# Reordered TensorE issue sequence in the causal-attention loop body: transposes of x and of the normalised output, row turning for routing, score units, value products and the V projection

A Trainium2 kernel in raw Bass, reviewed for correctness before it was run.

## The reference

~~~python
import numpy as np
import jax
import jax.numpy as jnp
def _softmax(x, axis=-1):
    return jax.nn.softmax(x, axis=axis)
def _gelu(x):
    return jax.nn.gelu(x, approximate=True)
def _silu(x):
    return jax.nn.silu(x)
def _sigmoid(x):
    return jax.nn.sigmoid(x)
def _layernorm(x, axis=-1, eps=1e-05):
    m = jnp.mean(x, axis=axis, keepdims=True)
    v = jnp.var(x, axis=axis, keepdims=True)
    return (x - m) / jnp.sqrt(v + eps)
def _scatter_add(tgt, idx, src, axis=0):
    return tgt.at[idx].add(src)
def _segment_sum(src, seg, n):
    return jax.ops.segment_sum(src, seg, n)
kernel_name = 'mk_seq_preln_d2_jaxref_r8_4b84d8'
def setup_inputs(seed: int=0):
    np.random.seed(seed)
    _w = jnp.asarray
    def _L0_attn_setup():
        import jax, jax.numpy as jnp
        import numpy as np
        B, S, D, H = (2, 256, 128, 16)
        DH = D // H
        key = jax.random.key(seed)
        ks = jax.random.split(key, 5)
        scale = 1.0 / np.sqrt(D)
        return {'in_features': jax.random.normal(ks[0], (B, S, D), jnp.float32), 'Wq': jax.random.normal(ks[1], (D, D), jnp.float32) * scale, 'Wk': jax.random.normal(ks[2], (D, D), jnp.float32) * scale, 'Wv': jax.random.normal(ks[3], (D, D), jnp.float32) * scale, 'Wo': jax.random.normal(ks[4], (D, D), jnp.float32) * scale}
    _L0_attn_in = _L0_attn_setup()
    def _L0_ffn_setup():
        import jax, jax.numpy as jnp
        import numpy as np
        NEG_INF = -1e+30
        def _moe_forward(x, router_w, router_b, w1, b1, w2, b2, top_k=2):
            B, S, D = x.shape
            E = router_w.shape[1]
            logits = jnp.einsum('bsd,de->bse', x, router_w) + router_b
            top_vals, top_idx = jax.lax.top_k(logits, top_k)
            keep = jax.nn.one_hot(top_idx, E, dtype=logits.dtype).sum(-2) > 0
            sparse_logits = jnp.where(keep, logits, NEG_INF)
            gating = jax.nn.softmax(sparse_logits, axis=-1)
            xf = x.reshape(-1, D)
            gf = gating.reshape(-1, E)
            h = jax.nn.relu(jnp.einsum('td,edh->eth', xf, w1) + b1[:, None, :])
            y = jnp.einsum('eth,ehd->etd', h, w2) + b2[:, None, :]
            out = jnp.einsum('etd,te->td', y, gf)
            return out.reshape(B, S, D)
        key = jax.random.key(seed)
        ks = jax.random.split(key, 5)
        B, S, D, E, H = (2, 256, 128, 8, 512)
        scale = 0.02
        return {'x': jax.random.normal(ks[0], (B, S, D), dtype=jnp.float32), 'router_w': jax.random.normal(ks[1], (D, E), dtype=jnp.float32) * scale, 'router_b': jnp.zeros((E,), dtype=jnp.float32), 'w1': jax.random.normal(ks[2], (E, D, H), dtype=jnp.float32) * scale, 'b1': jnp.zeros((E, H), dtype=jnp.float32), 'w2': jax.random.normal(ks[3], (E, H, D), dtype=jnp.float32) * scale, 'b2': jnp.zeros((E, D), dtype=jnp.float32)}
    _L0_ffn_in = _L0_ffn_setup()
    def _L1_attn_setup():
        import jax, jax.numpy as jnp
        import numpy as np
        import math
        B, N, E, D = (4, 1024, 128, 64)
        key = jax.random.key(seed)
        kx, kq, kk, kv, ko = jax.random.split(key, 5)
        x = jax.random.normal(kx, (B, N, E), dtype=jnp.float32)
        wq = jnp.sign(jax.random.normal(kq, (D, E), dtype=jnp.float32)) / math.sqrt(E)
        wk = jnp.sign(jax.random.normal(kk, (D, E), dtype=jnp.float32)) / math.sqrt(E)
        wv = jnp.sign(jax.random.normal(kv, (D, E), dtype=jnp.float32)) / math.sqrt(E)
        wo = jnp.sign(jax.random.normal(ko, (E, D), dtype=jnp.float32)) / math.sqrt(D)
        return {'x': x, 'wq': wq, 'wk': wk, 'wv': wv, 'wo': wo}
    _L1_attn_in = _L1_attn_setup()
    def _L1_ffn_setup():
        import jax, jax.numpy as jnp
        import numpy as np
        D_MODEL = 128
        MLP_DIM = 512
        N_EXPERTS = 8
        B, T = (4, 128)
        key = jax.random.key(seed)
        ks = jax.random.split(key, 7)
        scale_in = (1.0 / D_MODEL) ** 0.5
        scale_out = (1.0 / MLP_DIM) ** 0.5
        bound_g = (1.0 / D_MODEL) ** 0.5
        w_gate = jax.random.uniform(ks[0], (D_MODEL, N_EXPERTS), minval=-bound_g, maxval=bound_g, dtype=jnp.float32)
        b_gate = jax.random.uniform(ks[1], (N_EXPERTS,), minval=-bound_g, maxval=bound_g, dtype=jnp.float32)
        W1 = jax.random.uniform(ks[2], (N_EXPERTS, D_MODEL, MLP_DIM), minval=-scale_in, maxval=scale_in, dtype=jnp.float32)
        b1 = jnp.zeros((N_EXPERTS, MLP_DIM), dtype=jnp.float32)
        W2 = jax.random.uniform(ks[3], (N_EXPERTS, MLP_DIM, D_MODEL), minval=-scale_out, maxval=scale_out, dtype=jnp.float32)
        b2 = jnp.zeros((N_EXPERTS, D_MODEL), dtype=jnp.float32)
        x = jax.random.normal(ks[4], (B, T, D_MODEL), dtype=jnp.float32)
        return {'x': x, 'w_gate': w_gate, 'b_gate': b_gate, 'W1': W1, 'b1': b1, 'W2': W2, 'b2': b2}
    _L1_ffn_in = _L1_ffn_setup()
    _d = {'L0_attn_in_features': _L0_attn_in['in_features'], 'L0_attn_Wq': _L0_attn_in['Wq'], 'L0_attn_Wk': _L0_attn_in['Wk'], 'L0_attn_Wv': _L0_attn_in['Wv'], 'L0_attn_Wo': _L0_attn_in['Wo'], 'L0_ffn_router_w': _L0_ffn_in['router_w'], 'L0_ffn_router_b': _L0_ffn_in['router_b'], 'L0_ffn_w1': _L0_ffn_in['w1'], 'L0_ffn_b1': _L0_ffn_in['b1'], 'L0_ffn_w2': _L0_ffn_in['w2'], 'L0_ffn_b2': _L0_ffn_in['b2'], 'L1_attn_wq': _L1_attn_in['wq'], 'L1_attn_wk': _L1_attn_in['wk'], 'L1_attn_wv': _L1_attn_in['wv'], 'L1_attn_wo': _L1_attn_in['wo'], 'L1_ffn_w_gate': _L1_ffn_in['w_gate'], 'L1_ffn_b_gate': _L1_ffn_in['b_gate'], 'L1_ffn_W1': _L1_ffn_in['W1'], 'L1_ffn_b1': _L1_ffn_in['b1'], 'L1_ffn_W2': _L1_ffn_in['W2'], 'L1_ffn_b2': _L1_ffn_in['b2']}
    _x0 = _d['L0_attn_in_features']
    _d['L0_attn_in_features'] = jax.random.normal(jax.random.fold_in(jax.random.key(seed), 1), (16, 256, 128), dtype=_x0.dtype)
    del _x0
    return _d
def reference(L0_attn_in_features, L0_attn_Wq, L0_attn_Wk, L0_attn_Wv, L0_attn_Wo, L0_ffn_router_w, L0_ffn_router_b, L0_ffn_w1, L0_ffn_b1, L0_ffn_w2, L0_ffn_b2, L1_attn_wq, L1_attn_wk, L1_attn_wv, L1_attn_wo, L1_ffn_w_gate, L1_ffn_b_gate, L1_ffn_W1, L1_ffn_b1, L1_ffn_W2, L1_ffn_b2):
    def _L0_attn_ref(in_features, Wq, Wk, Wv, Wo):
        import jax, jax.numpy as jnp
        import numpy as np
        B, S, D, H = (2, 256, 128, 16)
        DH = D // H
        seq_len = in_features.shape[-2]
        q = in_features @ Wq.T
        k = in_features @ Wk.T
        v = in_features @ Wv.T
        def split(x):
            return jnp.moveaxis(x.reshape(*x.shape[:-1], H, DH), -3, -2)
        q, k, v = (split(q), split(k), split(v))
        scores = jnp.einsum('...hqd,...hkd->...hqk', q, k) / np.sqrt(DH)
        causal = jnp.triu(jnp.ones((seq_len, seq_len), bool), k=1)
        scores = jnp.where(causal, jnp.float32(-1000000000.0), scores)
        weights = jax.nn.softmax(scores, axis=-1)
        out = jnp.einsum('...hqk,...hkd->...hqd', weights, v)
        out = jnp.moveaxis(out, -3, -2).reshape(*in_features.shape[:-1], D)
        return out @ Wo.T
    def _L0_ffn_ref(x, router_w, router_b, w1, b1, w2, b2):
        import jax, jax.numpy as jnp
        import numpy as np
        NEG_INF = -1e+30
        def _moe_forward(x, router_w, router_b, w1, b1, w2, b2, top_k=2):
            B, S, D = x.shape
            E = router_w.shape[1]
            logits = jnp.einsum('bsd,de->bse', x, router_w) + router_b
            top_vals, top_idx = jax.lax.top_k(logits, top_k)
            keep = jax.nn.one_hot(top_idx, E, dtype=logits.dtype).sum(-2) > 0
            sparse_logits = jnp.where(keep, logits, NEG_INF)
            gating = jax.nn.softmax(sparse_logits, axis=-1)
            xf = x.reshape(-1, D)
            gf = gating.reshape(-1, E)
            h = jax.nn.relu(jnp.einsum('td,edh->eth', xf, w1) + b1[:, None, :])
            y = jnp.einsum('eth,ehd->etd', h, w2) + b2[:, None, :]
            out = jnp.einsum('etd,te->td', y, gf)
            return out.reshape(B, S, D)
        return _moe_forward(x, router_w, router_b, w1, b1, w2, b2, top_k=2)
    def _L1_attn_ref(x, wq, wk, wv, wo):
        import jax, jax.numpy as jnp
        import numpy as np
        import math
        B, N, E, D = (4, 1024, 128, 64)
        Q = jnp.einsum('bne,de->bnd', x, wq)
        K = jnp.einsum('bne,de->bnd', x, wk)
        V = jnp.einsum('bne,de->bnd', x, wv)
        energy = jnp.einsum('bnd,bne->bde', K, V)
        context = jnp.einsum('bnd,bde->bne', Q, energy)
        context = context * jnp.asarray(math.sqrt(3.0 / D), dtype=context.dtype)
        out = jnp.einsum('bnd,ed->bne', context, wo)
        return out
    def _L1_ffn_ref(x, w_gate, b_gate, W1, b1, W2, b2):
        import jax, jax.numpy as jnp
        import numpy as np
        D_MODEL = 128
        MLP_DIM = 512
        N_EXPERTS = 8
        B, T = (4, 128)
        b, t, d = x.shape
        x_flat = x.reshape(b * t, d)
        logits = x_flat @ w_gate + b_gate
        probs = jax.nn.softmax(logits, axis=-1)
        route_p = jnp.max(probs, axis=-1)
        route_idx = jnp.argmax(probs, axis=-1)
        h = jnp.einsum('nd,edm->enm', x_flat, W1) + b1[:, None, :]
        h = jax.nn.relu(h)
        y = jnp.einsum('enm,emd->end', h, W2) + b2[:, None, :]
        n = b * t
        out = y[route_idx, jnp.arange(n)] * route_p[:, None]
        return out.reshape(b, t, d)
    x = L0_attn_in_features
    x = x + _L0_attn_ref(_layernorm(x, axis=-1), L0_attn_Wq, L0_attn_Wk, L0_attn_Wv, L0_attn_Wo)
    x = x + _L0_ffn_ref(_layernorm(x, axis=-1), L0_ffn_router_w, L0_ffn_router_b, L0_ffn_w1, L0_ffn_b1, L0_ffn_w2, L0_ffn_b2)
    x = x + _L1_attn_ref(_layernorm(x, axis=-1), L1_attn_wq, L1_attn_wk, L1_attn_wv, L1_attn_wo)
    x = x + _L1_ffn_ref(_layernorm(x, axis=-1), L1_ffn_w_gate, L1_ffn_b_gate, L1_ffn_W1, L1_ffn_b1, L1_ffn_W2, L1_ffn_b2)
    return x
_drawn_inputs = setup_inputs
def setup_inputs(seed=0):
    import zlib
    import numpy as np
    out = dict(_drawn_inputs(seed))
    spreads = {'L0_ffn_router_b': (0.0, 0.1),
     'L0_ffn_b1': (0.0, 0.1),
     'L0_ffn_b2': (0.0, 0.1),
     'L1_ffn_b1': (0.0, 0.8),
     'L1_ffn_b2': (0.0, 2.0)}
    factors = {'L1_ffn_w_gate': 8.0, 'L1_ffn_b_gate': 8.0, 'L1_ffn_W1': 8.0, 'L1_ffn_W2': 8.0}
    for name, (base, spread) in spreads.items():
        noise = np.random.default_rng([zlib.crc32(name.encode()), seed]).standard_normal(out[name].shape)
        drawn = base * np.exp(spread * noise) if base else spread * noise
        out[name] = jnp.asarray(drawn.astype(out[name].dtype))
    for name, factor in factors.items():
        out[name] = (out[name] * factor).astype(out[name].dtype)
    return out
~~~

## The kernel before

This version passed the check below.

Parts that the change does not touch are left out, as marked.

~~~python
import concourse.bass as bass
from concourse import mybir
from concourse.alu_op_type import AluOpType as ALU
from contextlib import ExitStack
F32 = mybir.dt.float32
BF16 = mybir.dt.bfloat16
I32 = mybir.dt.int32
ACT = mybir.ActivationFunctionType
AX = mybir.AxisListType
P = 128
NSEQ, S, D = 16, 256, 128
TPS = S // P
NT = NSEQ * TPS
H, DH = 16, 8
NQ = H // 4
EPS = 1e-5
NPART = 3
E = 8
ROUTED = ((0, 6), (6, 8), (14, 8))
LATE = 22
HANDED = 4
YRING = 8
KS = NPART * NPART * DH
KM = KS + NPART
MASKED = -1e30
# ... lines 26 to 37 left out
def causal_attention(nc, t, dram, scratch):
    NU = 12
    NB = 4
    LEAD = 3
    EARLY = LEAD * TPS
    WR, LD = 1, NPART + NPART * NPART
    x, mean, rstd = t["x"], t["mean"], t["rstd"]
    with ExitStack() as ctx:
        def sb(name, shape, dt):
            return ctx.enter_context(nc.sbuf_tensor(name, shape, dt))
        def sem(name):
            return ctx.enter_context(nc.semaphore(name))
# ... lines 50 to 72 left out
        max_ps = ctx.enter_context(nc.psum_tensor("max_ps", [P, 2, 512], F32))
        sc_ps = ctx.enter_context(nc.psum_tensor("sc_ps", [P, 3, 512], F32))
        av_ps = ctx.enter_context(nc.psum_tensor("av_ps", [P, 512], F32))
        mix_ps = ctx.enter_context(nc.psum_tensor("mix_ps", [P, 2, 512], F32))
# ... lines 77 to 105 left out
        def bank_of(c):
            return 1 - c % 2 if isinstance(c, int) and c < LEAD else 1
        def v_bank(c):
            return 0 if isinstance(c, int) and c == 0 else 1
# ... lines 110 to 128 left out
        def run(eng, body, prologue, tail):
            prologue()
            for b in range(NSEQ):
                body(b, b % NB, s1=b + LEAD < NSEQ, s2=b + 1 < NSEQ, s4=b > 0)
            tail(NSEQ - 1, (NSEQ - 1) % NB)
        @block.tensor
        def _(pe):
            def transpose_x(c, r, normed):
                pe.wait_ge(xn_ready, c + 1)
                if counts(normed):
                    pe.wait_ge(on_ready, normed * 2)
                if isinstance(c, int) and c == 0:
                    pe.wait_ge(ident_ready, 2)
                before = c - 1 if isinstance(c, int) and c < LEAD else c
                if counts(before):
                    pe.wait_ge(resid_ready, before)
                for s in range(TPS):
                    last = nc.tensor.transpose(mix_ps[:, bank_of(c), s * P:(s + 1) * P], xn[:, s, :], ident[:])
                last.then_inc(xnT_done, 1)
            def turn_rows(b, g, h, pair):
                first, n = half(g, h)
                i = first + 2 * pair
                if 2 * pair >= n:
                    return
                bank = 1 - pair
                pe.wait_ge(r_xr_ready, i + 2)
                pe.wait_ge(on_ready, 2 * b)
                if bank == 1:
                    pe.wait_ge(resid_ready, min(b + LEAD, NSEQ))
                for k in range(2):
                    last = nc.tensor.transpose(mix_ps[:, bank, S + k * P:S + (k + 1) * P], rxr[:, i + k, 0, 0:D], ident[:])
                last.then_inc(r_xrT_done, 1)
            def turned(b):
                g, at = stage(b)
                return sum(half(g, at == "C")) // 2 if at in ("B", "C") else 0
            def logits(b, g, h):
                first, n = half(g, h)
                pe.wait_ge(r_xrT_ready, turned(b))
                pe.wait_ge(consts_loaded, 16 * 10)
                for k in range(n):
                    last = nc.tensor.matmul(mix_ps[:, 0, k * E:(k + 1) * E], rxrT[h][:, k * P:(k + 1) * P], t["wr0"][:],
                                            start=True, stop=True)
                last.then_inc(r_lg_done, 1)
            def rank(g):
                J = 2 * ROUTED[g][1]
                pe.wait_ge(r_picked, g + 1)
                out = mix_ps[:, 0, 0:(J + 1) * E].rearrange("p (j e) -> p j e", e=E)
                nc.tensor.matmul(out.rearrange("p j e -> p (j e)"), t["before"][:], rpick[:, 0:J + 1, :].rearrange("p j e -> p (j e)"),
                                 start=True, stop=False, skip_group_check=True)
                for j in range(J):
                    last = nc.tensor.matmul(out[:, j + 1:J + 1, :], t["onesb"][:],
                                            rpick[:, j:j + 1, :].to_broadcast([P, J - j, E]), start=False, stop=(j == J - 1),
                                            skip_group_check=True)
                last.then_inc(r_ranked, 1)
            def project_qk(c, r):
                g, at = stage(c - LEAD)
                if at in ("B", "C"):
                    pe.wait_ge(r_xrT_ready, half(g, at == "C")[0] // 2 + 1)
                pe.wait_ge(xnT_ready, c + 1)
                if isinstance(c, int) and c == 0:
                    pe.wait_ge(wqk_loaded, 32)
                nc.tensor.matmul(mix_ps[:, bank_of(c), 0:S], t["wq0"][:], xnT[r][:], start=True, stop=True)
                nc.tensor.matmul(mix_ps[:, bank_of(c), S:2 * S], t["wk0"][:], xnT[r][:], start=True, stop=True).then_inc(qk_done, 1)
            def project_v(c, r, normed, projected):
                if turned(c - 1):
                    pe.wait_ge(r_xrT_ready, turned(c - 1))
                pe.wait_ge(xnT_ready, c + 1)
                pe.wait_ge(resid_ready, projected)
                if counts(normed):
                    pe.wait_ge(on_ready, normed * 2)
                if isinstance(c, int) and c == 0:
                    pe.wait_ge(wvo_loaded, 32)
                for s in range(TPS):
                    last = nc.tensor.matmul(mix_ps[:, v_bank(c), s * P:(s + 1) * P], xnT[r][:, s * P:(s + 1) * P],
                                            t["wv0"][:], start=True, stop=True)
                last.then_inc(v_done, 1)
            def unit(c, r, k):
                if k == 0:
                    pe.wait_ge(stack_loaded[r], transfers(c, r, NB, LD))
                if k == 1 and counts(c):
                    pe.wait_ge(mT_ready, c)
                if counts(c * NU + k - 1):
                    pe.wait_ge(unit_reduced, c * NU + k - 1)
                s, h0, n = unit_heads(k)
                keys = P * (s + 1)
                bank = max_ps[:, (k + 1) % 2, :].rearrange("p (h k) -> p h k", k=keys)
                nc.tensor.matmul(bank[:, :, keys - P:keys], identb[:], t["mask_qk"][:, 0:n, :],
                                 start=True, stop=False, skip_group_check=True)
                for j in range(n):
                    last = nc.tensor.matmul(bank[:, j, :], qst[r][0:KS, h0 + j, s * P:(s + 1) * P],
                                            kst[r][0:KS, h0 + j, 0:keys], start=False, stop=True, skip_group_check=True)
                last.then_inc(unit_done, 1)
            def transpose_max(c):
                pe.wait_ge(mparts_ready, c + 1)
                out = max_ps[:, 0, :].bitcast(BF16)
                for s in range(TPS):
                    last = nc.tensor.transpose(out[:, s * P:(s + 1) * P], mpad[:, s, :], identb[:])
                last.then_inc(mT_done, 1)
            def scores(c, r, u):
                if u == 0:
                    pe.wait_ge(stack_loaded[r], transfers(c, r, NB, LD))
                    pe.wait_ge(mrows_loaded, (c + 1) * 16)
                    if c == 0:
                        pe.wait_ge(ones_loaded, 16 * NB)
                if counts(c * NQ + u):
                    pe.wait_ge(probs_ready, c * NQ + u)
                for bk in range(3):
                    keys = slice(0, P) if bk < 2 else slice(P, S)
                    if bk < 2:
                        for n in range(2):
                            h = head_of(u, 2 * bk + n)
                            last = nc.tensor.matmul(sc_ps[:, bk, n * S:(n + 1) * S], kst[r][0:KM, h, keys],
                                                    qst[r][0:KM, h, :], start=True, stop=True)
                    else:
                        for n in range(4):
                            last = nc.tensor.matmul(sc_ps[:, 2, n * P:(n + 1) * P], kst[r][0:KM, head_of(u, n), keys],
                                                    qst[r][0:KM, head_of(u, n), P:S], start=True, stop=True)
                last.then_inc(scores_done, 1)
            def values(c, r, u):
                if u == 0:
                    pe.wait_ge(v_ready, 2 * (c + 1))
                pe.wait_ge(probs_causal, c * NQ + u + 1)
                if u == 0 and counts(c):
                    pe.wait_ge(oT_ready, c)
                col = (u // 2) * S
                for j in range(4):
                    nc.tensor.matmul(av_ps[32 * j:32 * j + 32, col:col + S], vaug[r % 2][:, 0, head_of(u, j), :], pT[u][:, j * S:(j + 1) * S],
                                     start=(u % 2 == 0), stop=False, tile_position=(0, 32 * j), skip_group_check=True)
                for j in range(4):
                    last = nc.tensor.matmul(av_ps[32 * j:32 * j + 32, col + P:col + S], vaug[r % 2][:, 1, head_of(u, j), :],
                                            pT[u][:, 4 * S + j * P:4 * S + (j + 1) * P], start=False, stop=(u % 2 == 1),
                                            tile_position=(0, 32 * j), skip_group_check=True)
                last.then_inc(av_done, 1)
            def transpose_o(c, r):
                pe.wait_ge(oT_ready, c + 1)
                if counts(c):
                    pe.wait_ge(x_added, c)
                pe.wait_ge(v_ready, t_v(c) * 2)
                for s in range(TPS):
                    for u in range(NQ // 2):
                        last = nc.tensor.transpose(mix_ps[:, s, u * P:(u + 1) * P], oT[r % 2][:, u, s * P:(s + 1) * P], ident[:])
                last.then_inc(o_done, 1)
            def t_v(c):
                return c + 2 if not isinstance(c, int) else min(c + 2, NSEQ)
            def transpose_on(c):
                pe.wait_ge(on_ready, 2 * (c + 1))
                for s in range(TPS):
                    last = nc.tensor.transpose(mix_ps[:, 0, s * P:(s + 1) * P], on[:, s, :], ident[:])
                last.then_inc(onT_done, 1)
            def project_out(c):
                if turned(c + 1):
                    pe.wait_ge(r_xrT_ready, turned(c + 1))
                pe.wait_ge(onT_ready, c + 1)
                for s in range(TPS):
                    last = nc.tensor.matmul(mix_ps[:, 0, S + s * P:S + (s + 1) * P], onT[:, s * P:(s + 1) * P],
                                            t["wo0"][:], start=True, stop=True)
                last.then_inc(out_done, 1)
            def prologue():
                transpose_x(0, 0, 0)
                transpose_x(1, 1, 0)
                project_qk(0, 0)
                project_qk(1, 1)
                transpose_x(2, 2, 0)
                project_qk(2, 2)
                project_v(0, 0, 0, 2)
                pe.wait_ge(ident_ready, 3)
                for k in range(NU):
                    unit(0, 0, k)
                transpose_max(0)
            def body(b, r, s1=True, s2=True, s4=True):
                before, after, later = (r - 1) % NB, (r + 1) % NB, (r + LEAD) % NB
                projected = b + LEAD + 1 if s1 else NSEQ
                g, at = stage(b)
                def next_units(*ks):
                    if s2:
                        for k in ks:
                            unit(b + 1, after, k)
                if s4:
                    values(b - 1, before, 3)
                    transpose_max(b)
                next_units(0, 1)
                if s4:
                    transpose_o(b - 1, before)
                next_units(2, 3)
                scores(b, r, 0)
                next_units(4)
                if at == "B":
                    turn_rows(b, g, 0, 0)
                if at == "C":
                    turn_rows(b, g, 1, 0)
                if s1:
                    transpose_x(b + LEAD, later, b)
                if at == "B":
                    turn_rows(b, g, 0, 1)
                if at == "C":
                    turn_rows(b, g, 1, 1)
                if s4:
                    transpose_on(b - 1)
                next_units(5)
                scores(b, r, 1)
                next_units(6)
                if s1:
                    project_qk(b + LEAD, later)
                next_units(7)
                scores(b, r, 2)
                values(b, r, 0)
                next_units(8)
                values(b, r, 1)
                scores(b, r, 3)
                next_units(9, 10)
                if s4:
                    project_out(b - 1)
                if at == "B":
                    logits(b, g, 0)
                if at == "C":
                    logits(b, g, 1)
                if at == "D":
                    rank(g)
                next_units(11)
                values(b, r, 2)
                if s2:
                    project_v(b + 1, after, b, projected)
            def tail(b, r):
                values(b, r, 3)
                transpose_o(b, r)
                transpose_on(b)
                project_out(b)
            run(pe, body, prologue, tail)
        @block.scalar
        def _(act):
            def copy_xT(c, r):
                act.wait_ge(xnT_done, c + 1)
                if counts(c - NB + 1):
                    act.wait_ge(v_done, c - NB + 1)
                if counts(c - NB + 1):
                    act.wait_ge(qk_done, c - NB + 1)
                nc.scalar.copy(xnT[r][:], mix_ps[:, bank_of(c), 0:S]).then_inc(xnT_ready, 1)
            def first_part(c, r):
                act.wait_ge(qk_done, c + 1)
                if counts(c - 1):
                    act.wait_ge(parts_stored[r % 2], transfers(c - 2, r % 2, 2, WR))
                nc.scalar.copy(parts[r % 2][:, :, 0, :], mix_ps[:, bank_of(c), :].rearrange("p (w s) -> p w s", w=2)).then_inc(part1_ready, 1)
            def copy_mT(c, r):
                act.wait_ge(mT_done, c + 1)
                if counts(c * 16):
                    act.wait_ge(mrows_loaded, c * 16)
                nc.scalar.copy(mT[:], max_ps[:, 0, :].bitcast(BF16)[0:NPART * H, 0:S]).then_inc(mT_ready, 1)
            def exp(c, u):
                act.wait_ge(scores_done, c * NQ + u + 1)
                if counts((c - 1) * NQ + u + 1):
                    act.wait_ge(av_done, (c - 1) * NQ + u + 1)
                nc.scalar.activation(pT[u][:], sc_ps[:].rearrange("p a s -> p (a s)"), ACT.Exp,
                                     scale=float(DH) ** -0.5).then_inc(probs_ready, 1)
            def take_oT(c, r):
                act.wait_ge(av_done, NQ * (c + 1))
                nc.scalar.copy(oT[r % 2][:].rearrange("p u s -> p (u s)"), av_ps[:]).then_inc(oT_ready, 1)
            def copy_onT(c):
                act.wait_ge(onT_done, c + 1)
                if counts(c):
                    act.wait_ge(out_done, c)
                nc.scalar.copy(onT[:], mix_ps[:, 0, 0:S]).then_inc(onT_ready, 1)
            def route_deviations(g):
                first, n = ROUTED[g]
                act.wait_ge(r_var_ready, g + 1)
                nc.scalar.activation(ntmp[:, 4, first:first + n], ntmp[:, 3, first:first + n], ACT.Sqrt, bias=t["eps"][:]).then_inc(r_std_ready, 1)
                nc.scalar.activation(idle[:], t["eps"][:], ACT.Exp)
            def take_rows(g, h, pair):
                first, n = half(g, h)
                i = first + 2 * pair
                if 2 * pair >= n:
                    return
                act.wait_ge(r_xrT_done, i // 2 + 1)
                if 2 * g + h >= 2:
                    act.wait_ge(r_lg_done, 2 * g + h - 1)
                nc.scalar.copy(rxrT[h][:, 2 * pair * P:(2 * pair + 2) * P], mix_ps[:, 1 - pair, S:2 * S]).then_inc(r_xrT_ready, 1)
            def second_rows(g, h):
                first, n = half(g, h)
                act.wait_ge(r_xr_ready, first + n)
                nc.scalar.copy(rxr[:, first:first + n, 1, 0:D], rxr[:, first:first + n, 0, 0:D]).then_inc(r_both_ready, 1)
            def take_v(c, r):
                act.wait_ge(v_done, c + 1)
                if counts(NQ * (c - 1)):
                    act.wait_ge(av_done, NQ * (c - 1))
                pairs = vaug[r % 2][:].rearrange("p s (g i) w -> p (s g) i w", i=2)
                for i in range(2):
                    nc.scalar.copy(pairs[:, :, i, (DH + 1) * i:(DH + 1) * i + DH],
                                   mix_ps[:, v_bank(c), 0:S].rearrange("p (g i d) -> p g i d", i=2, d=DH)[:, :, i, :]).then_inc(v_ready, 1)
            def standard_deviations(n, tiles):
                act.wait_ge(var_ready, n)
                nc.scalar.activation(ntmp[:, 4, tiles], ntmp[:, 3, tiles], ACT.Sqrt, bias=t["eps"][:]).then_inc(std_ready, 1)
            def prologue():
                act.wait_ge(eps_ready, 1)
                nc.scalar.activation(idle[:], t["eps"][:], ACT.Sqrt)
                act.wait_ge(ones_ready, 1)
                for c in range(NB):
                    act.dma_start(kst[c][KS:KM, :, :].rearrange("a h s -> a (h s)").rearrange("a (n k) -> a n k", k=P),
                                  ones_row[:].unsqueeze(1).to_broadcast([NPART, H * S // P, P])).then_inc(ones_loaded, 16)
                standard_deviations(1, slice(0, EARLY))
                copy_xT(0, 0)
                copy_xT(1, 1)
                first_part(0, 0)
                first_part(1, 1)
                copy_xT(2, 2)
                stack_free(act, 0, 0, 0)
                load_queries(act, 0, 0)
                act.wait_ge(vaug_ready, 6)
                take_v(0, 0)
                first_part(2, 2)
                standard_deviations(2, slice(EARLY, NT))
                copy_mT(0, 0)
            def body(b, r, s1=True, s2=True, s4=True):
                g, at = stage(b)
                if s4:
                    take_oT(b - 1, (r - 1) % NB)
                if at == "A":
                    route_deviations(g)
                if at == "B":
                    second_rows(g, 0)
                if at == "C":
                    second_rows(g, 1)
                exp(b, 0)
                if s1:
                    copy_xT(b + LEAD, (r + LEAD) % NB)
                if at == "B":
                    take_rows(g, 0, 0)
                if at == "C":
                    take_rows(g, 1, 0)
                if s4:
                    copy_onT(b - 1)
                exp(b, 1)
                if at == "B":
                    take_rows(g, 0, 1)
                if at == "C":
                    take_rows(g, 1, 1)
                if s1:
                    first_part(b + LEAD, (r + LEAD) % NB)
                exp(b, 2)
                exp(b, 3)
                if s2:
                    take_v(b + 1, (r + 1) % NB)
                    copy_mT(b + 1, (r + 1) % NB)
            def tail(b, r):
                take_oT(b, r)
                copy_onT(b)
            run(act, body, prologue, tail)
        @block.vector
        def _(dve):
            def token_stats(first, end, closes):
                for i in range(first, end):
                    last = nc.vector.bn_stats(stats[:, i, :], x[:, i, :])
                if closes:
                    last.then_inc(scaling, 1)
            def scales(n, first, end):
                ts = slice(first, end)
                me, m2e, mo, m2o = stats[:, ts, 1], stats[:, ts, 2], stats[:, ts, 4], stats[:, ts, 5]
                dve.wait_ge(scaling, 4 * n - 3)
                nc.vector.tensor_tensor(mean[:, ts], me, mo, ALU.add)
                nc.vector.tensor_tensor(ntmp[:, 0, ts], me, mo, ALU.subtract)
                nc.vector.tensor_tensor(ntmp[:, 1, ts], m2e, m2o, ALU.add).then_inc(scaling, 1)
                dve.wait_ge(scaling, 4 * n - 2)
                nc.vector.tensor_scalar(mean[:, ts], mean[:, ts], 0.5, None, ALU.mult)
                nc.vector.scalar_tensor_tensor(out=ntmp[:, 2, ts], in0=ntmp[:, 0, ts], scalar=0.25, in1=ntmp[:, 0, ts],
                                               op0=ALU.mult, op1=ALU.mult).then_inc(scaling, 1)
                dve.wait_ge(scaling, 4 * n - 1)
                nc.vector.scalar_tensor_tensor(out=ntmp[:, 3, ts], in0=ntmp[:, 1, ts], scalar=1.0 / D, in1=ntmp[:, 2, ts],
                                               op0=ALU.mult, op1=ALU.add).then_inc(var_ready, 1)
                dve.wait_ge(std_ready, n)
                nc.vector.reciprocal(rstd[:, ts], ntmp[:, 4, ts]).then_inc(scaling, 1)
                dve.wait_ge(scaling, 4 * n)
            def normalise(c):
                if counts(c):
                    dve.wait_ge(xnT_done, c)
                for s in range(TPS):
                    i = c * TPS + s
                    last = nc.vector.tensor_scalar(xn[:, s, :], x[:, bass.ds(i, 1), :].rearrange("p a d -> p (a d)"),
                                                   mean[:, bass.ds(i, 1)], rstd[:, bass.ds(i, 1)], ALU.subtract, ALU.mult)
                last.then_inc(xn_ready, 1)
            def residual(c, r):
                dve.wait_ge(part1_ready, c + 1)
                if counts(c):
                    dve.wait_ge(parts_ready, c)
                nc.vector.tensor_tensor(resid[:], mix_ps[:, bank_of(c), :].rearrange("p (w s) -> p w s", w=2), parts[r % 2][:, :, 0, :],
                                        ALU.subtract).then_inc(resid_ready, 1)
                dve.wait_ge(resid_ready, c + 1)
                nc.vector.tensor_copy(parts[r % 2][:, :, 1, :], resid[:]).then_inc(part2_ready, 1)
            def reduce_unit(c, k):
                dve.wait_ge(unit_done, c * NU + k + 1)
                if k == 0:
                    if counts(3 * c):
                        dve.wait_ge(msplit, 3 * c)
                    if counts(c):
                        dve.wait_ge(mparts_ready, c)
                s, h0, n = unit_heads(k)
                nc.vector.reduce_max(mx[:, s, h0:h0 + n], max_ps[:, (k + 1) % 2, :].rearrange("p (h k) -> p h k", h=n),
                                     axis=AX.X).then_inc(unit_reduced, 1)
            def split_max(c):
                dve.wait_ge(unit_reduced, NU * (c + 1))
                if counts(c):
                    dve.wait_ge(mT_done, c)
# ... lines 528 to 617 left out
            def take_ranks(g):
                J = 2 * ROUTED[g][1]
# ... lines 620 to 624 left out
            def seat(g):
                first, n = ROUTED[g]
                J = 2 * n
# ... lines 628 to 631 left out
            def take_constants():
                dve.wait_ge(consts_loaded, 16 * 10)
                nc.vector.tensor_copy(t["before"][:], t["tri"][:, 0:P])
                nc.vector.tensor_copy(t["onesb"][:], t["tri"][:, P:2 * P])
                nc.vector.tensor_copy(rxr[:, :, :, D:D + 1].bitcast(I32).rearrange("p t k a -> p t (k a)"), t["ids"][:])
# ... lines 637 to 639 left out
            def prologue():
# ... lines 641 to 666 left out
                split_max(0)
            def body(b, r, s1=True, s2=True, s4=True):
                def next_units(*ks):
                    if s2:
                        for k in ks:
# ... lines 672 to 675 left out
                if at == "A":
                    route_scales(g)
                if s1:
                    normalise(b + LEAD)
                next_units(0, 1)
                if s4:
                    normalise_o(b - 1)
                next_units(2, 3, 4, 5)
                if at == "A" and g:
                    seat(g - 1)
                if at == "D":
                    first_top(g)
                next_units(6)
                if at == "A":
                    route_inverse(g)
# ... lines 691 to 693 left out
                if at == "D":
                    first_pick(g)
                next_units(7)
                if s1:
                    residual(b + LEAD, (r + LEAD) % NB)
                if at == "A":
                    route_rows(g, 1, 2)
                if at == "D":
                    second_top(g)
                next_units(8)
                if at == "A":
                    route_rows(g, 2, 4)
                if at == "B":
                    route_rows(g, 6, 8)
                if at == "D":
                    second_pick(g)
                next_units(9, 10, 11)
                if s2:
                    split_max(b + 1)
# ... lines 713 to 720 left out
                if at == "D":
                    take_ranks(g)
                if s4:
                    add_x(b - 1)
            def tail(b, r):
# ... lines 726 to 730 left out
        def _(pool):
# ... lines 732 to 753 left out
            def prologue():
# ... lines 755 to 762 left out
                nc.gpsimd.affine_select(out=t["mask_qk"][:], in_=t["mask_qk"][:], compare_op=ALU.is_ge, fill=MASKED,
                                        base=0, pattern=[[0, 4], [-1, P]], channel_multiplier=1).then_inc(ident_ready, 1)
                for c in range(LEAD):
                    other_parts(c, c)
            def body(b, r, s1=True, s2=True, s4=True):
                g, at = stage(b)
                drop_future(b, 0)
# ... lines 770 to 773 left out
                if at == "D" and g:
                    scatter(g - 1, 13, 14)
                if s1:
                    other_parts(b + LEAD, (r + LEAD) % NB)
                drop_future(b, 3)
                if at in ("A", "B", "C") and g:
# ... lines 780 to 786 left out
        def _(sp):
# ... lines 788 to 803 left out
            def prologue():
# ... lines 805 to 823 left out
                load_stack(2, 2)
            def body(b, r, s1=True, s2=True, s4=True):
                if s1:
                    store_parts(b + LEAD, (r + LEAD) % NB)
                if s2:
                    load_rows(b + 1, (r + 1) % NB)
                if b == NSEQ - 2:
                    sp.wait_ge(scores_done, NQ * b)
                    load_pack(nc, sp, t, dram, 0)
                if s1:
                    load_stack(b + LEAD, (r + LEAD) % NB, b + 2)
            run(sp, body, prologue, lambda b, r: None)
FF = 512
FC = FF // P
CAP = NT * P
RT = P
NTHR = CAP // RT
REGION = CAP + RT
PK = 2 * FF + FC
NOWHERE = 1 << 20
def n_tiles(slots):
    return 2 * (((slots * NT * P - E) // RT + E + 1) // 2)
NCST = E + NTHR + n_tiles(2) + E + E + 1
FIRST_SEQS = LATE // TPS
PHASES = ((0, 10), (10, 18), (18, 36))
SECOND = ((0, 7), (7, 20))
NI1, NI2 = n_tiles(2) // 2, n_tiles(1) // 2
NIT = NI1 + NI2
NFIRST = 26
XRING = 6
# ... lines 854 to 940 left out
DL = 64
SCALED = ((0, 2), (2, 2), (4, 3), (7, 4), (11, 2), (13, 3))
LATER = ((0, 8), (8, 8), (16, 6), (22, 6), (28, 4))
PIECES = ((0, 2), (2, 2), (4, 4), (8, 4), (12, 4), (16, 6), (22, 4), (26, 6))
FIRST_PIECES = 6
# ... lines 946 to 949 left out
def experts(nc, t, dram, ys):
    GT = NT - LATE
    J = 2 * GT
    CUTS = ((0, 4), (4, 4), (8, GT - 8))
    W0, W1, WL = D + 1, 2 * (D + 1), D + E
    SLOT, RING = 32, YRING
    SLOTS = NSEQ + 4
# ... lines 957 to 964 left out
    with ExitStack() as ctx:
        def sb(name, shape, dt=F32):
            return ctx.enter_context(nc.sbuf_tensor(f"{name}_e", shape, dt))
        def ring(name, shape, n=2, dt=F32):
            return [sb(f"{name}{i}", shape, dt) for i in range(n)]
        def ps(name, shape):
            return ctx.enter_context(nc.psum_tensor(f"{name}_e", shape, F32))
        def sem(name):
            return ctx.enter_context(nc.semaphore(f"{name}_e"))
# ... lines 974 to 1561 left out
        def _(pe):
# ... lines 1563 to 1581 left out
            def second(i):
# ... lines 1583 to 1591 left out
                last.then_inc(y_done, 1)
            def turn_rows(h):
                first, n = CUTS[h]
                pe.wait_ge(xr1_ready, first + n)
# ... lines 1596 to 1607 left out
            def rank_late():
                pe.wait_ge(picked1, 1)
                nc.tensor.matmul(ranks1.rearrange("p j e -> p (j e)"), t["before"][:], pick1[:].rearrange("p j e -> p (j e)"),
                                 start=True, stop=False, skip_group_check=True)
                for j in range(J):
# ... lines 1613 to 1654 left out
            def rank(g):
# ... lines 1656 to 1661 left out
                out = ranks_of(g)
                nc.tensor.matmul(out.rearrange("p j e -> p (j e)"), t["before"][:], pick[:, 0:n + 1, :].rearrange("p j e -> p (j e)"),
                                 start=True, stop=False, skip_group_check=True)
                for j in range(n):
# ... lines 1666 to 1681 left out
            for i in range(NI1 + 1):
# ... lines 1683 to 1696 left out
                if i == 0:
                    turn_rows(0)
                    turn_rows(1)
                if i == 1:
                    turn_rows(2)
                if i == 2:
                    logits()
# ... lines 1704 to 1723 left out
def program(nc, dram):
    ys = nc.dram_tensor("expert_rows", (2 * NT * P, D), F32).ap()
    scratch = [nc.dram_tensor(f"parts_scratch{i}", (2, NPART, DH, H, S), BF16).ap() for i in range(2)]
    with ExitStack() as ctx:
        t = {"queue0": nc.dram_tensor("expert_queues0", (E * REGION, D + 1), F32).ap(), "queue1": nc.dram_tensor("expert_queues1", (E * REGION, 2 * (D + 1)), F32).ap(), "packs_loaded": ctx.enter_context(nc.semaphore("packs_loaded")), "scattered": ctx.enter_context(nc.semaphore("scattered"))}
        for name in ("scattered_b", "scattered_c", "scattered1", "scattered_d", "tabled"):
            t[name] = ctx.enter_context(nc.semaphore(name))
        t["tails_stored"] = ctx.enter_context(nc.semaphore("tails_stored"))
        t["y_stored"] = [ctx.enter_context(nc.semaphore(f"y_stored{i}")) for i in range(YRING)]
        t["loaded"] = [ctx.enter_context(nc.semaphore(f"loaded{i}")) for i in range(8)]
        def alloc(c, *named):
            for name, shape, dt in named:
                t[name] = c.enter_context(nc.sbuf_tensor(name, shape, dt))
        alloc(ctx, ("x", [P, NT, D], F32), ("stats", [P, NT, 6], F32), ("mean", [P, NT], F32), ("rstd", [P, NT], F32),
              ("ntmp", [P, 5, NT], F32), ("eps", [P, 1], F32), ("ident", [P, P], F32), ("identb", [P, P], BF16),
              ("wr0", [D, E], F32), ("br0", [P, E], F32), ("wr1", [D, E], F32), ("br1", [P, E], F32),
              ("cst", [P, NCST], F32), ("ids", [P, NT, 2], I32), ("tri", [P, 2 * P], F32), ("before", [P, P], BF16), ("onesb", [P, P], BF16),
              ("wq1", [DL, D], F32), ("wkv1", [DL, 2 * D], F32), ("wo1", [DL, D], F32),
              ("gates", [P, 2, NT], F32), ("pads", [P, 2 * NIT], I32), ("tidx", [P, 2, 2 * NIT], I32), ("tails", [P, E], I32), ("nothing", [P, 2 * (D + 1)], F32),
              ("rxr", [P, NT, 2, D + 1], F32), ("rseats", [P, 2, NT], mybir.dt.uint32), ("top", [P, 2, NT], F32), ("filled", [P, E], F32), ("wpack0", [P, E, PK + D], F32))
        t["tables"] = [ctx.enter_context(nc.sbuf_tensor(f"tiles{n}", [P] + shape, F32)) for n, shape in enumerate(
            ([E, NTHR], [2 * E], [2 * E], [NI1, 2 * E], [NI1, 2 * E], *([NI1],) * 5, [2 * E], [E + 1]))]
        with ExitStack() as c1:
# ... lines 1747 to 1749 left out
            for k, name in enumerate(("qst", "kst")):
                t[name] = [shared[:, (2 * k + i) * H * S:(2 * k + i + 1) * H * S].rearrange("p (h s) -> p h s", s=S) for i in range(2)]
                t[name] += [c1.enter_context(nc.sbuf_tensor(f"{name}{i}", [P, H, S], BF16)) for i in range(2, 4)]
            t["vaug"] = [c1.enter_context(nc.sbuf_tensor(f"vaug{i}", [P, TPS, H, 32], F32)) for i in range(2)]
            causal_attention(nc, t, dram, scratch)
        experts(nc, t, dram, ys)
def kernel(**inputs):
# ... lines 1757 to 1789 left out
    dram = {k: nc.dram_tensor(f"in_{k}", a.shape, mybir.dt.from_np(a.dtype), kind="ExternalInput").ap() for k, a in arrays.items()}
    dram["out"] = nc.dram_tensor("out_x", (NT * P, D), F32, kind="ExternalOutput").ap()
# ... lines 1792 to 1795 left out
~~~

## The change

The change reorders TensorE's work within one sequence's trip so that results other engines need are produced earlier. The transposes of the next normalised x and of the normalised attention output go ahead of the first score block, the two row-turning pairs are grouped behind it, and score unit 8 goes ahead of the first value product. The V projection is issued before the last two value products, and the fourth value product now closes its own trip instead of opening the next one.

~~~diff
--- before.py
+++ after.py
@@ -303,37 +303,34 @@
                     if s2:
                         for k in ks:
                             unit(b + 1, after, k)
                 if s4:
-                    values(b - 1, before, 3)
                     transpose_max(b)
                 next_units(0, 1)
                 if s4:
                     transpose_o(b - 1, before)
                 next_units(2, 3)
+                if s1:
+                    transpose_x(b + LEAD, later, b)
+                if s4:
+                    transpose_on(b - 1)
                 scores(b, r, 0)
                 next_units(4)
                 if at == "B":
                     turn_rows(b, g, 0, 0)
+                    turn_rows(b, g, 0, 1)
                 if at == "C":
                     turn_rows(b, g, 1, 0)
-                if s1:
-                    transpose_x(b + LEAD, later, b)
-                if at == "B":
-                    turn_rows(b, g, 0, 1)
-                if at == "C":
                     turn_rows(b, g, 1, 1)
-                if s4:
-                    transpose_on(b - 1)
                 next_units(5)
                 scores(b, r, 1)
                 next_units(6)
                 if s1:
                     project_qk(b + LEAD, later)
                 next_units(7)
                 scores(b, r, 2)
+                next_units(8)
                 values(b, r, 0)
-                next_units(8)
                 values(b, r, 1)
                 scores(b, r, 3)
                 next_units(9, 10)
                 if s4:
@@ -344,13 +341,13 @@
                     logits(b, g, 1)
                 if at == "D":
                     rank(g)
                 next_units(11)
-                values(b, r, 2)
                 if s2:
                     project_v(b + 1, after, b, projected)
+                values(b, r, 2)
+                values(b, r, 3)
             def tail(b, r):
-                values(b, r, 3)
                 transpose_o(b, r)
                 transpose_on(b)
                 project_out(b)
             run(pe, body, prologue, tail)
~~~

## The check

The check is the build for the chip, then a run in the instruction-level simulator with its race detector on. The run must end, and the outputs must be finite and agree with the reference within bounds. The ways it can end:

A. it passes
B. a data race: two accesses to the same memory (SBUF, PSUM or DRAM) that nothing orders, a PSUM bank conflict among them
C. a semaphore race: a wait that different increments can meet, or an increment or clear that is not ordered with a wait and can change what the wait sees
D. deadlock or hang: instructions wait on each other for ever, whether the build finds the cycle, the simulator stops, or the run times out
E. NaN or inf turns up in an output or on the way
F. wrong values: finite, but they differ from the reference by more than the check allows
G. a read of memory that was never written or still holds another tile's data, or an access out of bounds
H. the build refuses the kernel: no space, an operand or instruction that the hardware rules do not allow, or a check of the builder such as low-precision accumulation
I. the chip stops the program with an error

## The review, before the run

Only TensorE's program order changes. Every wait, increment and operand is as before, so the question is which orderings came from the old sequence alone.

**Counts and deadlock.** `values(b, r, 3)` used to open trip b+1 (or the tail) and now ends trip b. Its place before `transpose_max(b+1)` is the same, and each `av_done` is still issued once, in order u = 0..3. `take_oT` still sees `NQ * (c + 1)`.

`project_v(b+1)` now precedes `values(b, r, 2)`. It waits for `resid_ready` b+4, `xnT_ready` b+2 and `on_ready` 2b. `residual(b+3)` needs `part1_ready`, which comes from `project_qk` earlier in the trip, and no value product. Of the value products, `take_v(b+1)` needs only `av_done` 4b. There is no cycle.

`unit(b+1, 8)` before `values(b, r, 0)` needs unit 6 reduced, which does not depend on values.

The early `transpose_x(b+3)` needs `xn_ready` b+4, `on_ready` 2b and `resid_ready` b+3. VectorE issues `normalise(b + LEAD)` and `normalise_o(b - 1)` before it reduces units 2 to 5, and `transpose_o(b-1)` is already issued. This is safe.

**max_ps, sc_ps, av_ps.** Units alternate banks and wait for the unit two back to be reduced. Scores wait for `probs_ready`. The value groups keep their order, so the `start` at u = 2 clears only finished groups. These are safe.

**mix_ps data.** `turn_rows` writes columns S:2S. Pair 0 goes to bank 1, guarded by `resid_ready`. Pair 1 goes to bank 0, whose old `project_out` result was released by `x_added` in `transpose_o`. `project_qk` and `project_out` still wait for `r_xrT_ready`. No live bytes are overwritten, so values should be right if nothing collides.

**mix_ps banks, the least trusted place.** The PSUM page of the Trainium skill says two engines on the same bank and quadrant collide even at disjoint columns. The old code respects this: `turn_rows` waits for `on_ready, 2 * b` although `normalise_o` reads only columns 0:S and the turn writes S:2S. The old order was pair 0 (bank 1), `transpose_x` (bank 1), pair 1 (bank 0), `transpose_on` (bank 0). ScalarE runs `copy_xT`, `take_rows(..., 0)`, `copy_onT`, `exp(b, 1)`, `take_rows(..., 1)`. `copy_xT` waited for `xnT_done` and so followed both writes to bank 1. `copy_onT` waited for `onT_done` and so followed both writes to bank 0.

The new order is `transpose_x` (bank 1), `transpose_on` (bank 0), `scores(b, r, 0)`, unit 4, pair 0 (bank 1), pair 1 (bank 0). `xnT_done` now fires before pair 0 is written. ScalarE's `copy_xT(b+3)` reads `mix_ps[:, 1, 0:S]` while TensorE may write `mix_ps[:, 1, S:2S]`, on all four quadrants.

For an ordering, TensorE would have to wait for `xnT_ready` b+4 before pair 0. Its waits on that path are these:
- `scores(b, r, 0)`: `stack_loaded`, `mrows_loaded` (b+1)*16, and `probs_ready` 4b, which is `exp(b-1, 3)`.
- Unit 4: `unit_reduced` 12(b+1)+3, from VectorE, which does not wait for `copy_xT(b+3)`.
- `turn_rows`: `r_xr_ready`; `on_ready` 2b; `resid_ready` b+3, which is `residual(b+2)` of the trip before.

None covers `copy_xT(b+3)`. In the other direction, `copy_xT` waits only for `xnT_done`, `v_done` and `qk_done`, none after pair 0. The accesses are unordered in B and C trips that also have s1.

Pair 1 has the same gap against `copy_onT(b-1)` in bank 0: nothing there waits for `onT_ready` b. A long `exp(b, 0)` ahead of `copy_xT` may keep them apart in time, but that is timing, not a semaphore.

**Other mix_ps pairs.** `take_v` against `transpose_o` is held by `v_ready`. `first_part` against `residual` is held by `part1_ready`. `take_ranks` precedes `add_x` on VectorE.

**Shapes, space, numerics.** These are unchanged.

Chances: A 13, B 79, C 2, D 3, E 0.5, F 1, G 0.5, H 0.5, I 0.5.

Forecast: B

## The result

The version failed with a data race.

~~~text
PsumBankConflict: PSUM bank conflict (core 0): Activation READ(mix_ps) and the earlier PE WRITE(mix_ps) both use PSUM bank 7, partitions 0-31, and nothing orders them: the earlier instruction is PE instruction #713 and engine Activation is only synchronized with PE instructions through #708. Two engines may not access one 2048-byte PSUM bank within the same 32-partition quadrant at the same time, reads included and whether or not their bytes overlap (here partitions 0-127 on PE and 0-127 on Activation): the bank is one single-ported RAM per partition and the hardware does not arbitrate. On trn2 the NEFF runs to completion and NRT reports TRAINIUM_NC_ERROR_TYPE_PSUM_COLLISION (NRT_EXEC_COMPLETED_WITH_ERR, code 1004), a colliding read can return corrupted data and a colliding Activation or DVE write is mostly dropped; measured for every pairing of a PE write, an Activation read or write and a DVE read or write in one block, clean across quadrants and across banks. Order the two with a semaphore wait, or put them on different banks. (neuron-cc's scheduler fences such pairs, in a pass concourse does not run; Tile serializes the accesses to each PSUM bank.)
Prior Instruction I-995 :  PE Matmult out=[dt.float32@mix_ps_set+896:[[1024, 128], [1, 128]]] in=[dt.float32@ident_set:[[128, 128], [1, 128]], dt.float32@rxr_set+258:[[8256, 128], [1, 128]]] start_tensor_calc=True stop_tensor_calc=True is_transpose=True tile_size=(128, 128) tile_position=(0, 0)  update:S[r_xrT_done]++1
Current Instruction I-2998 : ACT TensorCopy wait:S[qk_done]>=5 out=[dt.float32@xnT0_set:[[256, 128], [1, 256]]] in=[dt.float32@mix_ps_set+512:[[1024, 128], [1, 256]]]  update:S[xnT_ready]++1
~~~

## The repair

A later version passed the same check. Against the failing version:

~~~diff
--- before.py
+++ after.py
@@ -149,18 +149,21 @@
                 first, n = half(g, h)
                 i = first + 2 * pair
                 if 2 * pair >= n:
                     return
                 bank = 1 - pair
                 pe.wait_ge(r_xr_ready, i + 2)
                 pe.wait_ge(on_ready, 2 * b)
                 if bank == 1:
                     pe.wait_ge(resid_ready, min(b + LEAD, NSEQ))
+                    pe.wait_ge(xnT_ready, min(b + LEAD + 1, NSEQ))
+                else:
+                    pe.wait_ge(onT_ready, b)
                 for k in range(2):
                     last = nc.tensor.transpose(mix_ps[:, bank, S + k * P:S + (k + 1) * P], rxr[:, i + k, 0, 0:D], ident[:])
                 last.then_inc(r_xrT_done, 1)
             def turned(b):
                 g, at = stage(b)
                 return sum(half(g, at == "C")) // 2 if at in ("B", "C") else 0
             def logits(b, g, h):
                 first, n = half(g, h)
                 pe.wait_ge(r_xrT_ready, turned(b))
@@ -437,27 +440,27 @@
                 g, at = stage(b)
                 if s4:
                     take_oT(b - 1, (r - 1) % NB)
                 if at == "A":
                     route_deviations(g)
                 if at == "B":
                     second_rows(g, 0)
                 if at == "C":
                     second_rows(g, 1)
-                exp(b, 0)
                 if s1:
                     copy_xT(b + LEAD, (r + LEAD) % NB)
+                if s4:
+                    copy_onT(b - 1)
+                exp(b, 0)
                 if at == "B":
                     take_rows(g, 0, 0)
                 if at == "C":
                     take_rows(g, 1, 0)
-                if s4:
-                    copy_onT(b - 1)
                 exp(b, 1)
                 if at == "B":
                     take_rows(g, 0, 1)
                 if at == "C":
                     take_rows(g, 1, 1)
                 if s1:
                     first_part(b + LEAD, (r + LEAD) % NB)
                 exp(b, 2)
                 exp(b, 3)
~~~

## Which parts matter

Each of these was run through the same check:

- only the part of the repair at lines 158 to 158 (from `for k in range(2):`) of the failing version: passed the check
- only the part of the repair at lines 446 to 449 (from `exp(b, 0)`) of the failing version: failed with a data race ("RaceCondition: Single-core race (core 0) / WRITE(onT) without proper synchronization with prior op WRITE(onT) which is Activation instruction #37, but this WRITE is only synchronized with Activation instructions through #35. / Prior Instruction I-2869 : ACT TensorCopy wait:S[onT_done]>=1 out=[dt.float32@onT_set:[[256, 128], [1, 256]]] in=[dt.float32@mix_ps_set:[[1024, 128], [1, 256]]]  update:S[onT_ready]++1")
- only the part of the repair at lines 453 to 454 (from `if s4:`) of the failing version: deadlocked ("DeadlockException: Deadlock detected! / simulate(): machine quiescent with 32 timeline(s) still parked — deadlock: /   core 0 I-2884: parked on SemWait { wait: SyncWait { sync_type: semaphore, id: 145, ant_name: Some("v_done"), wait_mode: sem_ge_imm, wait_value: Some(3), wait_reg: None }, receive_overhead_ns: 4 }")

## Why

**The fault.** The change moved `transpose_x(b + LEAD, later, b)` and `transpose_on(b - 1)` ahead of `scores(b, r, 0)`. Both `turn_rows` pairs now follow unit 4. `turn_rows` was left as it was. Before the move, `xnT_done` came after pair 0 in TensorE's order, so ScalarE's `copy_xT` followed both writes to bank 1. After the move, `xnT_done` comes earlier and says nothing about pair 0.

**Reading the message.**
- `mix_ps_set+896` is 512 + 256 + 128: bank 1, column `S + P`, so k = 1 of pair 0.
- `rxr_set+258` is one tile of 2 × 129 elements, so `i + k` = 1 and i = 0. This is group 0, first half.
- The read of `mix_ps_set+512` into `xnT0_set` with `S[qk_done]>=5` is `copy_xT` with c − NB + 1 = 5. That gives c = 8 and trip b = 5.
- `max_ps`, `sc_ps` and `av_ps` take 2 + 3 + 1 banks, so PSUM bank 7 is `mix_ps` bank 1.

**The instruction numbers.** The prologue issues 60 TensorE instructions and a full trip without routing 124. Trip 0 lacks 10. This takes units 0 to 3 as having four heads and the others two; `unit_heads` is left out, but that split fits 16 heads, 12 units and 512 columns.

Trips 0 to 4 therefore end at 670. In trip 5, 38 more run through `scores(b, r, 0)`, which gives #708. Unit 4 is #709 to #711 and pair 0 is #712 and #713.

ScalarE runs `exp(b, 0)` before `copy_xT`, and its wait on `scores_done` orders ScalarE through #708. Nothing orders it through #713. In the other direction, no TensorE wait before pair 0 covers `copy_xT(8)`. The columns differ (0:S against S:2S), but the bank and quadrants are the same.

**What cures it.** The waits added in `turn_rows` passed on their own, so they are the repair. `pe.wait_ge(xnT_ready, min(b + LEAD + 1, NSEQ))` is 9 in trip 5, the count after `copy_xT(8)`. Pair 0 is therefore written only after the read has finished. This is a real order between the two engines and does not merely silence the check.

`pe.wait_ge(onT_ready, b)` does the same for pair 1 in bank 0 against `copy_onT(b - 1)`. The new waits do not deadlock against ScalarE's old order, as that run shows. `copy_onT` stands behind `take_rows` of pair 0, and TensorE issues pair 0 before it waits for pair 1.

**What does not cure it.** The two ScalarE parts are halves of one move and fail apart for reasons of their own.
- The first half leaves `copy_onT(b - 1)` in the trip twice. The reported earlier write waits for `S[onT_done]>=1`, which is `copy_onT(0)` in trip 1, and the repeat overwrites `onT` with no wait for that first write to finish.
- The second half leaves no `copy_onT` in the body. In trip 1, TensorE reaches `project_out(0)`, which waits for `onT_ready` 1, before `project_v(2)`. ScalarE parks in `take_v(2)` on `v_done` 3, as the message shows.

Together they put the two copies ahead of `exp(b, 0)`, so the new TensorE waits need not stand behind that activation. The check does not need them.

**Not settled.** Each wait alone was not run. By the code, dropping the `onT_ready` wait leaves pair 1 unordered with `copy_onT`. The whole ScalarE move without the waits was not run, nor was any timing.

## On a chip

The hazard is real on a chip: the Trainium skill's page "PSUM — Partial Sum Buffer" says that a TensorE write and a ScalarE access overlapping in one bank and quadrant raise the collision error, and that the colliding reader mostly gets wrong data, even at disjoint columns. Here that could corrupt `xnT`, and the tool message says the run would end with code 1004. Whether the two accesses overlap in time on hardware is shown by nothing here.

## The review in hindsight

The review named the fault, the bank, the two instructions and the letter. The step that decided it was writing down the old and new order of writes per `mix_ps` bank, and seeing that "`xnT_done` now fires before pair 0 is written". It then went through TensorE's waits before pair 0 and found that none covers `copy_xT(b+3)`. It also found the twin gap of pair 1 against `copy_onT(b-1)`, which the repair closes with a wait of its own.

One step was thin. "`copy_xT` waits only for `xnT_done`, `v_done` and `qk_done`" leaves out what ScalarE inherits from earlier in its own stream. `exp(b, 0)` stands ahead of `copy_xT` and waits for `scores_done`, so ScalarE is ordered through the end of `scores(b, r, 0)`. The review treats that `exp` as timing only. The order it gives stops five TensorE instructions short of the offending write, so the conclusion holds, but that wait should have been counted before being dismissed.

## What to carry to other kernels

When instructions on one engine are reordered, list for each PSUM bank the old order of writes and the completion semaphore each reader relied on. A semaphore raised by a later write often covers an earlier write to the same bank, and moving that later write ahead of the earlier one removes the cover without touching any wait. Check this by bank and quadrant, since disjoint columns of one bank can still collide within a quadrant. Count the reader's inherited waits as well as its own, and check whether they reach past the write that lost its cover; if they do not, check whether the writer waits for the read.
